# A change to a kernel

A Trainium2 kernel in raw Bass. Each change is traced through the code before it is run; then its result is given, and at the end why.

## The inputs

From the reference program:

~~~python
kernel_name = 'mk_gnn_preln_d4_gnn_r32_d20f0c'
~~~

The reference program's inputs, by name, type and shape:

~~~text
x: float32 [3125, 64]
src: int32 [53125]
dst: int32 [53125]
edge_attr_16: float32 [53125, 16]
edge_attr_64: float32 [53125, 64]
edge_attr_9: float32 [53125, 9]
edge_type_8: int32 [53125]
L0_gnn_W1: float32 [136, 64]
L0_gnn_b1: float32 [64]
L0_gnn_W2: float32 [64, 64]
L0_gnn_b2: float32 [64]
L1_gnn_W: float32 [64, 256]
L1_gnn_W_edge: float32 [16, 256]
L1_gnn_att_src: float32 [4, 64]
L1_gnn_att_dst: float32 [4, 64]
L1_gnn_att_edge: float32 [4, 64]
L1_gnn_bias: float32 [256]
L1_gnn_Wp: float32 [256, 64]
L1_gnn_bp: float32 [64]
L1_gnn_gamma: float32 [64]
L1_gnn_beta: float32 [64]
L2_gnn_W: float32 [64, 64]
L2_gnn_b: float32 [64]
L3_gnn_Wq: float32 [64, 128]
L3_gnn_Cqk: float32 [64, 9, 128]
L3_gnn_Cv: float32 [64, 9, 128]
L3_gnn_k_w1: float32 [64, 64]
L3_gnn_k_b1: float32 [64]
L3_gnn_k_w2: float32 [64, 128]
L3_gnn_k_b2: float32 [128]
L3_gnn_v_w1: float32 [64, 64]
L3_gnn_v_b1: float32 [64]
L3_gnn_v_w2: float32 [64, 128]
L3_gnn_v_b2: float32 [128]
L3_gnn_W_out: float32 [128, 64]
L3_gnn_W_self: float32 [64, 64]
L3_gnn_gamma: float32 [64]
L3_gnn_beta: float32 [64]
~~~

## The kernel

This version passes the check below. Parts that the changes do not touch are left out, as marked.

~~~python
from contextlib import ExitStack
import concourse.bass as bass
from concourse import mybir
F32 = mybir.dt.float32
BF16 = mybir.dt.bfloat16
I32 = mybir.dt.int32
ALU = mybir.AluOpType
ACT = mybir.ActivationFunctionType
AX = mybir.AxisListType
N = 3125
D = 64
E = 53125
PN = 125
NJ = N // PN
W = 128
NT = -(-E // (32 * W)) * 32
EP = NT * W
GT = 4
UG = 8
UT = GT * UG
NI = NT // UT
NW = N + W
# ... lines 23 to 51 left out
def build(nc, A, out):
    with ExitStack() as ctx:
# ... lines 54 to 69 left out
        psum = ctx.enter_context(nc.psum_tensor("psum", [128, 8 * 512], F32))
        bank = [psum[:, b * 512:(b + 1) * 512] for b in range(8)]
# ... lines 72 to 75 left out
        acc = sb("acc", [128, 3, NW])
# ... lines 77 to 109 left out
        with nc.Block() as block:
# ... lines 111 to 151 left out
            def _(dve):
                c = Chain(dve, c_dve)
                c.mark(dve.memset(acc[:], 0.0))
# ... lines 155 to 190 left out
        def transpose_steps(pe, s_t, s_free, src=H):
            for r, (j0, n) in enumerate(rounds(NJ, 4)):
# ... lines 193 to 197 left out
        def transposed_copy_steps(act, s_t, s_free, dst=HT):
            for r, (j0, n) in enumerate(rounds(NJ, 4)):
                act.wait_ge(s_t, r + 1)
                act.activation(dst[0:D, j0 * PN:(j0 + n) * PN], bank[r % 2][0:D, 0:n * PN], ACT.Copy).then_inc(s_free, 1)
        def gather_program(ga, pool, table, width, s_g, s_used, ring=UG, per=1):
            for g in range(NT // GT):
# ... lines 204 to 206 left out
                for t in range(GT):
                    o = ga[:, (k % ring) * GT + t, 0:width]
                    pool.indirect_dma_start(o, None, table, bass.IndirectOffsetOnAxis(
# ... lines 210 to 227 left out
        def bases_of(eng, i, k):
            _, values = nc.values_load_multi_w_load_instructions(
                base_i[0:1, bass.ds(i * UT + k * GT, GT)], engines=[eng.engine], min_val=0, max_val=N - 1,
                skip_runtime_bounds_check_because="a destination is a node")
            return values
        def window_loads(win, eng, i, k, table, width, s_w, s_used, s_step, tiles=range(GT), ring=UG):
            starts = bases_of(eng, i, k)
            wait(eng, s_used, i * UG + (k - ring + 1))
            eng.sem_inc(s_step, 1)
            for t in tiles:
                b = starts[t]
                eng.dma_start(win[:, (k % ring) * GT + t, 0:width], table[bass.ds(b, W), :]).then_inc(s_w[k % ring], 16)
        DR = 4
        def place_load(dl, eng, i, k, s_dl, s_oT, s_step):
            wait(eng, s_oT, i * UG + (k - DR + 1))
            eng.sem_inc(s_step, 1)
            cols = bass.ds((i * UG + k) * GT * W, GT * W)
# ... lines 245 to 248 left out
        def one_hot_ring_step(one, dve, i, k, s_one):
            dve.tensor_tensor(one[:, k * GT:(k + 1) * GT, :], iota_row[:].unsqueeze(1).to_broadcast([128, GT, 128]),
                              dloc[:, bass.ds(i * UT + k * GT, GT)].unsqueeze(2).to_broadcast([128, GT, 128]),
# ... lines 252 to 256 left out
        with nc.Block() as block:
# ... lines 258 to 262 left out
            def _(act):
                ln_std_step(act, n0_var, n0_std, 1)
                transposed_copy_steps(act, n0_t, n0_tc)
                for r, (j0, n) in enumerate(rounds(NJ, 4)):
# ... lines 267 to 270 left out
            def _(pe):
                pe.wait_ge(n0_dve, 8)
                transpose_steps(pe, n0_t, n0_tc)
                for r, (j0, n) in enumerate(rounds(NJ, 4)):
# ... lines 275 to 293 left out
        e0_sp, e0_one, e0_oT, e0_rel, e0_P, e0_pre, e0_ms, e0_S, e0_acc = [sem("e0_" + x) for x in
            ("sp", "one", "oT", "rel", "P", "pre", "ms", "S", "acc")]
# ... lines 296 to 306 left out
        with nc.Block() as block:
# ... lines 308 to 313 left out
            def _(sp):
                def body(i, k):
                    place_load(dl, sp, i, k, e0_dl, e0_oT, e0_sp)
                    cols = bass.ds((i * UG + k) * GT * W, GT * W)
# ... lines 318 to 326 left out
            def _(act):
                def messages(i, k):
# ... lines 329 to 334 left out
                    act.activation(edge_a[:, bass.ds(g * GT, GT), :], P[:, :, D:D + 4], ACT.Copy).then_inc(e0_ms, 1)
# ... lines 336 to 339 left out
            def _(pe):
                def sums(i, k):
                    g = i * UG + k
                    pe.wait_ge(e0_ms, g * 3 + 3)
                    wait(pe, e0_acc, (g - 1) * GT)
                    for t in range(GT):
                        last = pe.matmul(bank[4 + k % 2][0:MS, t * 128:(t + 1) * 128], msg[:, k % 2, t, :], one[:, k * GT + t, :],
                                         start=True, stop=True)
                    last.then_inc(e0_S, 1)
                def body(i, k):
# ... lines 350 to 361 left out
                    if back(i, k, 2):
                        sums(*back(i, k, 2))
                each_group(pe, body)
                sums(NI - 1, UG - 2)
                sums(NI - 1, UG - 1)
            @block.vector
            def _(dve):
                def add_sums(i, k, starts):
                    g = i * UG + k
                    dve.wait_ge(e0_S, g + 1)
                    for t, b in enumerate(starts):
                        wait(dve, e0_acc, g * GT + t)
                        a = acc[0:MS, 0, bass.ds(b, W)]
                        dve.tensor_tensor(a, a, bank[4 + k % 2][0:MS, t * 128:(t + 1) * 128], ALU.add).then_inc(e0_acc, 1)
# ... lines 376 to 382 left out
                def body(i, k):
# ... lines 384 to 390 left out
                    old = back(i, k, 3)
                    if old:
                        starts = bases_of(dve, *old)
                    if before(i, k):
                        with_gathered(*before(i, k))
                    if old:
                        add_sums(*old, starts)
                each_group(dve, body)
                with_gathered(NI - 1, UG - 1)
                for k in range(UG - 3, UG):
                    add_sums(NI - 1, k, bases_of(dve, NI - 1, k))
        layer.close()
        m0_m, m0_dve, m0_f = [sem("m0_" + x) for x in ("m", "dve", "f")]
        with nc.Block() as block:
            @block.tensor
            def _(pe):
                for r, (j0, n) in enumerate(rounds(NJ, 4)):
                    if r >= 2:
                        pe.wait_ge(m0_f, r - 1)
                    for j in range(n):
                        last = pe.matmul(bank[r % 2][0:PN, j * 128:j * 128 + MS], acc[0:MS, 0, (j0 + j) * PN:(j0 + j + 1) * PN],
# ... lines 412 to 414 left out
            def _(dve):
                c = Chain(dve, m0_dve)
                c.link(dve.tensor_tensor(X[:], X[:], H[:], ALU.add))
                for r, (j0, n) in enumerate(rounds(NJ, 4)):
# ... lines 419 to 454 left out
            sems_of["bank"] = psum_bank
# ... lines 456 to 460 left out
        def softmax_dve_0(dve, S, c, c0, heads):
            R = heads * SG
            c.mark(dve.tensor_copy(dsth[:, 0:R].rearrange("p (h t) -> p h t", h=heads), rows_of(dst_f[:, bass.ds(c0, SG)], heads)))
            c.link(dve.tensor_copy(prow[:, 0:heads, 1:SG + 1], rows_of(pl[:, bass.ds(c0, SG)], heads)))
# ... lines 465 to 470 left out
            c.link(dve.tensor_tensor_scan(f1[0:R, :], pen[0:R, 0:128], S["bank"][0:R, 0:128], -BIG, ALU.add, ALU.max))
            dve.sem_inc(S["f1"], 1)
        def softmax_dve_2(dve, S, c, q, c0, heads):
            R = heads * SG
            dve.wait_ge(S["ml"], q + 1)
            c.link(dve.tensor_copy(crow[:, 0:heads, 1:SG + 1], S["bank"][0:1, 256:256 + R].rearrange("p (h t) -> p h t", h=heads)))
            c.link(dve.tensor_tensor_scan(flat(lrow, heads), flat(prow, heads), flat(crow, heads), -BIG, ALU.add, ALU.max))
            c.mark(dve.tensor_copy(crow[:, 0:heads, 0:1], lrow[:, 0:heads, SG:SG + 1]))
            c.link(dve.tensor_tensor(cshift[:, 0:heads, :], lrow[:, 0:heads, 0:SG], rows_of(ql[:, bass.ds(c0, SG)], heads), ALU.add))
# ... lines 480 to 483 left out
            c.link(dve.tensor_copy(ccol[0:R, :], S["bank"][0:R, 384:385]))
            c.link(dve.tensor_tensor_scan(f1[0:R, :], pen[0:R, 0:128], S["bank"][0:R, 0:128], ccol[0:R, 0:1], ALU.add, ALU.max))
# ... lines 486 to 496 left out
        def softmax_pe_0(pe, S, q, heads, scores=am):
# ... lines 498 to 626 left out
        WD = 4 * 64
# ... lines 628 to 645 left out
        HY = WD
        TW = HY + 4
        GW = TW + D
        T1 = dram("T1", [N, GW])
        ytab = acc[0:PN, 1:3, :].rearrange("p a n -> p (a n)")[:, 0:NJ * TW].rearrange("p (j f) -> p j f", f=TW)
# ... lines 651 to 655 left out
        with nc.Block() as block:
            @block.gpsimd
            def _(pool):
                pool.memset(acc[:, 0, :], 0.0).then_inc(n1_p, 1)
# ... lines 660 to 683 left out
            def _(dve):
# ... lines 685 to 699 left out
                c.link(dve.tensor_copy(ytab[:, :, HY:TW], asd[:, :, 0:4]))
# ... lines 701 to 715 left out
                for j in range(1, NJ, 2):
                    dve.wait_ge(n1_y, j + 1)
                    dve.tensor_copy(ytab[:, j, 0:HY], bank[j % 4][0:PN, 0:HY]).then_inc(n1_yo, 1)
                dve.wait_ge(n1_p, 2)
            @block.scalar
            def _(act):
                ln_std_step(act, n1_var, n1_std, 1)
                transposed_copy_steps(act, n1_t, n1_tc)
                for j in range(0, NJ, 2):
                    act.wait_ge(n1_y, j + 1)
                    act.activation(ytab[:, j, 0:HY], bank[j % 4][0:PN, 0:HY], ACT.Copy).then_inc(n1_ye, 1)
            @block.tensor
            def _(pe):
# ... lines 729 to 731 left out
                last.then_inc(n1_pw, 1)
                pe.wait_ge(n1_dve, 15)
                c = Chain(pe, n1_pp)
                for h in range(4):
                    P = slice(64 * (h % 2), 64 * (h % 2) + 64)
                    c.link(pe.matmul(bank[5][0:D, h * D:(h + 1) * D], wT[P, h // 2, :], wp[P, h // 2, :], start=True, stop=True))
                for g in range(2):
                    last = pe.matmul(bank[7][0:PN, 0:D], biasb[:, g, :], wp[:, g, :], start=(g == 0), stop=(g == 1))
                last.then_inc(n1_pw, 1)
                transpose_steps(pe, n1_t, n1_tc)
                pe.wait_ge(n1_tc, len(rounds(NJ, 4)))
                for j in range(NJ):
                    last = pe.matmul(bank[6][0:PN, j * 8:(j + 1) * 8], HT[:, j * PN:(j + 1) * PN],
                                     wsd[:].rearrange("k a h -> k (a h)"), start=True, stop=True)
                last.then_inc(n1_m, 1)
                pe.wait_ge(n1_dve, 17)
                for j in range(NJ):
                    if j >= 4:
                        pe.wait_ge(n1_ye if j % 2 == 0 else n1_yo, (j - 4) // 2 + 1)
                    pe.matmul(bank[j % 4][0:PN, 0:HY], HT[:, j * PN:(j + 1) * PN], ww0[:], start=True, stop=True).then_inc(n1_y, 1)
        layer.close()
        G = NT // GT
        HY = 4 * D
        TW = HY + 4
        CT = 32
        CG = CT // GT
# ... lines 758 to 764 stand in the diff
        e1_w = [sem(f"e1_w{k}") for k in range(UG)]
        e1_dl = [sem(f"e1_dl{k}") for k in range(DR)]
        e1_dr = [sem(f"e1_dr{k}") for k in range(2)]
        (e1_rows, e1_set, e1_oa, e1_one, e1_ta, e1_oT, e1_P, e1_c, e1_al, e1_T, e1_top, e1_r1, e1_x, e1_e, e1_f0, e1_sum, e1_r2,
         e1_rv, e1_rh, e1_ab, e1_B, e1_ex, e1_wy, e1_ms, e1_ml, e1_S, e1_spec, e1_fix, e1_fold, e1_lr, e1_exs, e1_hT, e1_own, e1_acc) = [
            sem("e1_" + x) for x in
            ("rows", "set", "oa", "one", "ta", "oT", "P", "c", "al", "T", "top", "r1", "x", "e", "f0", "sum", "r2",
             "rv", "rh", "ab", "B", "ex", "wy", "ms", "ml", "S", "spec", "fix", "fold", "lr", "exs", "hT", "own", "acc")]
        ga = tmp("ga1", [128, RA * GT, GW])
        gb = acc[:, 1:3, :].rearrange("p a n -> p (a n)")[:, 0:(RG - RA) * GT * GW].rearrange("p (t f) -> p t f", f=GW)
        win = tmp("win1", [128, UT, 24], BF16)
        one = HT_all[:, 0:OR * GT * 128].rearrange("p (t n) -> p t n", n=128)
        oneT = tmp("oneT1", [128, 2, GT * W], BF16)
        dl = tmp("dl1", [128, DR, GT * W], BF16)
        msg = HT_all[:, 1536:1536 + 2 * GT * (D + 4)].rearrange("p (a t f) -> p a t f", a=2, t=GT)
        last_i = tmp("last_i", [128, NT + 1], I32)
        meet = tmp("meet", [128, 3, NT + 1])
        spec = tmp("spec", [128, NT])
        pfirst = tmp("pfirst", [128, NT])
        rows_sg = tmp("rows_sg", [128, 2, 258])
        span = tmp("span", [128, NC])
        gaps = tmp("gaps", [128, 3, CT + 1])
        delta = tmp("delta", [128, CT])
        sel_h = tmp("sel_h", [128, 128])
        sel_o = tmp("sel_o", [128, D + 4])
        lr = tmp("lr", [128, 2, 128])
# ... lines 791 to 813 left out
        def rows_of_group(g, a, b):
            k = g % RG
            return ga[:, k * GT:(k + 1) * GT, a:b] if k < RA else gb[:, (k - RA) * GT:(k - RA + 1) * GT, a:b]
# ... lines 817 to 819 left out
        with nc.Block() as block:
            @block.gpsimd
            def _(pool):
                for g in range(G):
# ... lines 824 to 826 left out
                    for t in range(GT):
                        pool.indirect_dma_start(rows_of_group(g, 0, GW)[:, t, :], None, T1, bass.IndirectOffsetOnAxis(
                            ap=src_i[:, g * GT + t:g * GT + t + 1], axis=0)).then_inc(e1_g[g % RG], 16)
            @block.sync
            def _(sp):
# ... lines 832 to 838 left out
                for g in range(G):
# ... lines 840 to 843 left out
                    starts = bases_of(sp, g // UG, g % UG)
                    if g >= UG:
                        sp.wait_ge(e1_P, g - UG + 1)
                    for t in range(GT):
                        sp.dma_start(win[:, g % UG * GT + t, :], T1W[bass.ds(starts[t], W), :]).then_inc(e1_w[g % UG], 16)
# ... lines 849 to 851 left out
            def _(act):
                def places(g):
                    act.wait_ge(e1_dl[g % DR], (g // DR + 1) * 16)
                    if g >= 2:
                        act.wait_ge(e1_P, g - 1)
                    o = oneT[:, g % 2, :]
                    act.activation(o, dl[:, g % DR, :], ACT.Abs, bias=iota_p[:, 0:1], scale=-1.0).then_inc(e1_ta, 1)
                    act.wait_ge(e1_ta, g + 1)
                    act.activation(o, o, ACT.Relu, bias=ones_c[:, 0:1], scale=-1.0).then_inc(e1_oT, 1)
                def one_hots(g):
                    if g >= OR:
                        act.wait_ge(e1_S, g - OR + 1)
                    t0 = g % OR * GT
                    for t in range(GT):
                        act.activation(one[:, t0 + t, :], iota_row[:], ACT.Abs, bias=dloc[:, g * GT + t:g * GT + t + 1],
                                       scale=-1.0).then_inc(e1_oa, 1)
                    act.wait_ge(e1_oa, (g + 1) * GT)
                    o = one[:, t0:t0 + GT, :]
                    act.activation(o, o, ACT.Relu, bias=ones_c[:, 0:1], scale=-1.0).then_inc(e1_one, 1)
                def loop_weights(g):
                    c, t0 = g // CG, g % CG * GT
                    act.wait_ge(e1_ex, c + 1)
                    if g >= 2:
                        act.wait_ge(e1_S, g - 1)
                    act.activation(msg[:, g % 2, :, D:D + 4], hrow(ex1[:, c % 2, 1, :])[:, :, t0:t0 + GT].rearrange("p h t -> p t h"),
                                   ACT.Copy).then_inc(e1_ml, 1)
                def exponents(c):
                    act.wait_ge(e1_x, c + 1)
                    act.activation(wt, wt, ACT.Exp).then_inc(e1_e, 1)
                    act.activation(tiny[:, 2:3], tiny[:, 1:2], ACT.Exp).then_inc(e1_f0, 1)
                def back_on_edges(c):
                    act.wait_ge(e1_B, c + 1)
                    if c >= 2:
                        act.wait_ge(e1_ms, (c - 1) * CG)
                        act.wait_ge(e1_ml, (c - 1) * CG)
                    act.activation(ex1[:, c % 2].rearrange("p a r -> p (a r)"), lt[:, 256:512], ACT.Copy).then_inc(e1_ex, 1)
                def rows_out(c):
                    act.wait_ge(e1_T, c + 1)
                    if c:
# ... lines 891 to 909 stand in the diff
                    pe.wait_ge(e1_oT, g + 1)
                    pe.wait_ge(e1_w[g % UG], (g // UG + 1) * 64)
                    c, t0 = g // CG, g % CG * GT
                    if g % CG == 0 and c >= 2:
                        pe.wait_ge(e1_al, c - 1)
                    for t in range(GT):
                        for q in range(3):
                            last = pe.matmul(bank[c % 2][:, (t0 + t) * 8:(t0 + t + 1) * 8], oneT[:, g % 2, t * W:(t + 1) * W],
                                             win[:, g % UG * GT + t, q * 8:(q + 1) * 8], start=q == 0, stop=q == 2)
                    last.then_inc(e1_P, 1)
                def sums(g):
                    c = g // CG
                    pe.wait_ge(e1_ms, g + 1)
                    pe.wait_ge(e1_ml, g + 1)
                    pe.wait_ge(e1_one, g + 1)
                    if g >= 2:
                        pe.wait_ge(e1_acc, (g - 1) * GT)
                    for t in range(GT):
                        last = pe.matmul(bank[4 + g % 2][0:D + 4, t * 128:(t + 1) * 128], msg[:, g % 2, t, :],
                                         one[:, g % OR * GT + t, :], start=True, stop=True)
                    last.then_inc(e1_S, 1)
                    if g % CG == 0:
                        pe.wait_ge(e1_exs, c + 1)
                        if c >= 2:
                            pe.wait_ge(e1_fix, c - 1)
                    for t in range(GT):
                        at = g % CG * GT + t
                        last = pe.matmul(part_of(c), exs[:, c % 2, at::CT], rows_of_group(g, TW, GW)[:, t, :], start=at == 0, stop=at == CT - 1)
                    last.then_inc(e1_spec, 1)
                def logits_in_rows(c):
                    pe.wait_ge(e1_al, c + 1)
                    if c:
                        pe.wait_ge(e1_ex, c)
                    pe.transpose(lt[:, 0:128], lg[:, 0, :], ident[:])
                    pe.transpose(lt[:, 128:256], lg[:, 1, :], ident[:]).then_inc(e1_T, 1)
                def tops_in_rows(c):
                    pe.wait_ge(e1_top, c + 1)
                    pe.matmul(rb[:, 0:2 * CT], sel_h[:], diag[:].rearrange("p a t -> p (a t)"), start=True, stop=True).then_inc(e1_r1, 1)
                def sums_in_rows(c):
                    pe.wait_ge(e1_sum, c + 1)
                    pe.matmul(rb[:, 0:2 * CT], sel_h[:], diag[:].rearrange("p a t -> p (a t)"), start=True, stop=True).then_inc(e1_r2, 1)
                def carried_weights(c):
                    pe.wait_ge(e1_rv, c + 1)
                    pe.matmul(rb[0:D + 4, 128:130], sel_o[:], rv[:], start=True, stop=True).then_inc(e1_rh, 1)
                def weights_on_edges(c):
                    pe.wait_ge(e1_ab, c + 1)
                    pe.transpose(lt[:, 256:384], ab[:, 0, :], ident[:])
                    pe.transpose(lt[:, 384:512], ab[:, 1, :], ident[:]).then_inc(e1_B, 1)
                def turned(c):
                    pe.wait_ge(e1_fix, c)
                    pe.transpose(rb[0:D, 256:260], ratio[:], ident[0:4, 0:4]).then_inc(e1_fold, 1)
                def projected(c):
                    pe.wait_ge(e1_hT, c)
                    for h in range(4):
                        last = pe.matmul(rb[0:D, 264:265], ww0[:, h * D:(h + 1) * D], heldT[:, h:h + 1], start=h == 0, stop=h == 3)
                    last.then_inc(e1_own, 1)
                pe.wait_ge(e1_set, 3)
# ... lines 967 to 990 stand in the diff
                acc_n = [0]
                def constants():
                    dve.memset(last_i[:, 0:1], -2).then_inc(e1_set, 1)
                    k.mark(dve.memset(meet[:], 0.0))
                    k.mark(dve.memset(sel_o[:], 0.0))
                    k.mark(dve.memset(fwd[:, 0, CT:CT + 1], -BIG))
                    k.mark(dve.memset(fwd[:, 1, CT:CT + 1], 0.0))
                    k.mark(dve.memset(bwd[:, 0, CT:CT + 1], -BIG))
                    k.mark(dve.memset(bwd[:, 1, CT:CT + 1], 0.0))
                    k.mark(dve.memset(held[:], 0.0))
                    dve.memset(ones_c[:], 1.0).then_inc(e1_set, 1)
                    heads = ident[:].rearrange("p (h t) -> p h t", h=4)
                    k.mark(dve.tensor_reduce(delta[:], ident[:].rearrange("p (h t) -> p t h", h=4), AX.X, ALU.add))
                    k.link(dve.tensor_reduce(tiny[:, 0:4], heads, AX.X, ALU.add))
                    k.mark(dve.tensor_copy(sel_h[:].rearrange("p (h t) -> p h t", h=4), tiny[:, 0:4].unsqueeze(2).to_broadcast([128, 4, CT])))
                    for a in (0, D):
                        k.mark(dve.tensor_copy(sel_o[:, a:a + 4].unsqueeze(2), heads[:, :, 0:1]))
                    k.mark(dve.tensor_scalar(pfirst[:], first[:], -1.0, BIG, ALU.add, ALU.mult))
                    dve.wait_ge(e1_rows, 16)
                    k.mark(dve.tensor_tensor(meet[:, 0, 0:NT], last_i[:, 1:NT + 1], last_i[:, 0:NT], ALU.is_equal))
                    k.mark(dve.tensor_tensor(meet[:, 1, 0:NT], base_i[:], last_i[:, 0:NT], ALU.is_equal))
                    k.mark(dve.tensor_tensor(meet[:, 2, 0:NT - 1], base_i[:, 0:NT - 1], base_i[:, 1:NT], ALU.is_equal))
                    k.mark(dve.tensor_tensor(span[:], base_i[:, 0:NT:CT], last_i[:, CT:NT + 1:CT], ALU.is_equal))
                    ends = last_i[:, CT:NT + 1:CT].unsqueeze(2).to_broadcast([128, NC, CT])
                    k.link(dve.tensor_tensor(spec[:].rearrange("p (c t) -> p c t", c=NC), dst_i[:].rearrange("p (c t) -> p c t", c=NC),
                                             ends, ALU.is_equal))
                    dve.sem_inc(e1_set, 1)
                def logits(c):
# ... lines 1019 to 1027 left out
                    while g < (c + 1) * CG:
# ... lines 1029 to 1031 left out
                        y = ga[:, k0 * GT:(k0 + n) * GT, HY:HY + 4] if k0 < RA else gb[:, (k0 - RA) * GT:(k0 - RA + n) * GT, HY:HY + 4]
# ... lines 1033 to 1089 left out
                                                  ALU.mult, ALU.add))
                    k.mark(dve.tensor_tensor(edge[:, 0, :], fwd[:, 1, 0:CT], meet[:, 1, t0:t0 + CT], ALU.mult))
                    k.link(dve.tensor_tensor(edge[:, 1, :], bwd[:, 1, 1:CT + 1], meet[:, 1, t0 + 1:t0 + CT + 1], ALU.mult))
                    k.mark(dve.tensor_copy(tiny[:, 3:4], edge[:, 0, 0:1]))
                    dve.wait_ge(e1_c, k.n)
                    at_own_row()
                    k.link(dve.tensor_tensor_scan(scan[:, 0, :], same_of(c)[:, 0:128], top[:], ecol[:, 0:1], ALU.mult, ALU.add))
                    k.link(dve.tensor_tensor(ecol[:, 1:2], ecol[:, 1:2], scan[:, 0, 127:128], ALU.add))
                    k.link(dve.tensor_tensor_scan(full[:, ::-1], gap_of(c)[:, 128:0:-1], scan[:, 0, ::-1], ecol[:, 1:2], ALU.add, ALU.max))
                    k.link(dve.reciprocal(full[:], full[:]))
                    k.link(dve.tensor_tensor(ab, wt, full[:].unsqueeze(1).to_broadcast([128, 2, 128]), ALU.mult))
                    dve.sem_inc(e1_ab, 1)
                def carried(c):
                    t0 = c * CT
                    k.link(dve.tensor_tensor(tiny[:, 4:5], tiny[:, 3:4], bwd[:, 1, 0:1], ALU.add))
                    k.link(dve.reciprocal(tiny[:, 4:5], tiny[:, 4:5]))
                    k.mark(dve.scalar_tensor_tensor(rv[:, 0:1], tiny[:, 3:4], tiny[:, 4:5], meet[:, 1, t0:t0 + 1], ALU.mult, ALU.subtract))
                    k.link(dve.scalar_tensor_tensor(rv[:, 1:2], tiny[:, 3:4], tiny[:, 4:5], span[:, c:c + 1], ALU.mult, ALU.mult))
                    dve.sem_inc(e1_rv, 1)
                def ratios(c):
                    dve.wait_ge(e1_rh, c + 1)
                    k.link(dve.tensor_copy(rho[:, c % 2, :], rb[0:D + 4, 128:130]))
                def hold(c):
                    dve.wait_ge(e1_spec, c * CG)
                    k.link(dve.scalar_tensor_tensor(held[:], held[:], rho[0:4, (c - 1) % 2, 1:2], part_of(c - 1), ALU.mult, ALU.add))
                    k.link(dve.tensor_scalar(ratio[:], held[:], rho[0:4, c % 2, 0:1], None, ALU.mult))
                    dve.sem_inc(e1_fix, 1)
# ... lines 1117 to 1124 stand in the diff
                    k.mark(dve.tensor_tensor(a, a, rb[0:D, 264:265], ALU.add))
                    a = acc[D:D + 4, 0, bass.ds(start, 1)]
                    k.mark(dve.scalar_tensor_tensor(a, a, rho[D:D + 4, c % 2, 0:1], a, ALU.mult, ALU.add))
                    dve.wait_ge(e1_c, k.n)
                def weigh(g):
                    c, t0 = g // CG, g % CG * GT
                    dve.wait_ge(e1_ex, c + 1)
                    if g % CG == 0:
                        if c >= 2:
                            dve.wait_ge(e1_spec, (c - 1) * CG)
                        dve.tensor_tensor(hrow(exs[:, c % 2, :]), hrow(ex1[:, c % 2, 0, :]),
                                          spec[:, c * CT:(c + 1) * CT].unsqueeze(1).to_broadcast([128, 4, CT]), ALU.mult).then_inc(e1_exs, 1)
# ... lines 1137 to 1163 stand in the diff
                        tops(c)
                    if x % CG == 2 and soft:
                        highest(c)
                    if x % CG == 3 and soft:
                        sums_of_rows(c)
                    if x % CG == 4 and soft:
                        weights(c)
                    if x % CG == 5 and soft:
# ... lines 1172 to 1185 stand in the diff
        la = tmp("la", [PN, NJ, 4])
        yl = tmp("yl", [PN, 2, 4, D])
        m1_t, m1_dve, m1_la, m1_y, m1_act = [sem("m1_" + x) for x in ("t", "dve", "la", "y", "act")]
        m1_var, m1_std = sem("m1_var"), sem("m1_std")
        XC = tmp("m1_XC", [PN, NJ, D])
        yn = tmp("m1_yn", [PN, NJ, D])
        tab = tmp("m1_tab", [PN, NJ, 2 * D])
        ELU = 2 + 4 * len(rounds(NJ, 4))
        own = lambda j0, n: ytab[:, j0:j0 + n, 0:HY].rearrange("p j (h o) -> p j h o", h=4)
        with nc.Block() as block:
            @block.tensor
            def _(pe):
                for r, (j0, n) in enumerate(rounds(NJ, 4)):
                    if r >= 2:
                        pe.wait_ge(m1_la, r - 1)
                    for j in range(n):
                        last = pe.transpose(bank[r % 2][0:PN, j * 128:j * 128 + D + 4], acc[0:D + 4, 0, (j0 + j) * PN:(j0 + j + 1) * PN],
                                            ident[0:D + 4, 0:D + 4])
                    last.then_inc(m1_t, 1)
            @block.sync
            def _(sp):
                for r, (j0, n) in enumerate(rounds(NJ, 4)):
                    sp.dma_start(ytab[:, j0:j0 + n, :], T1.rearrange("(j p) f -> p j f", p=PN)[:, j0:j0 + n, 0:HY]).then_inc(m1_l[r], 16)
            @block.gpsimd
            def _(pool):
                for r, (j0, n) in enumerate(rounds(NJ, 4)):
                    pool.wait_ge(m1_la, r + 1)
                    pool.wait_ge(m1_l[r], 16)
                    y = own(j0, n)
                    pool.tensor_tensor(y, y, la[:, j0:j0 + n, :].unsqueeze(3).to_broadcast([PN, n, 4, D]), ALU.mult).then_inc(m1_y, 1)
            @block.vector
            def _(dve):
                c = Chain(dve, m1_dve)
                c.link(dve.tensor_scalar(st[:, 6, :], cnt[:], 0.0, None, ALU.is_equal))
                def with_loops(r):
                    j0, n = rounds(NJ, 4)[r]
                    dve.wait_ge(m1_y, r + 1)
                    c.link(dve.tensor_reduce(yl[:, r % 2, 0:n, :], own(j0, n).rearrange("p j h o -> p j o h"), AX.X, ALU.add))
                    c.link(dve.tensor_tensor(XC[:, j0:j0 + n, :], XC[:, j0:j0 + n, :], yl[:, r % 2, 0:n, :], ALU.add))
                for r, (j0, n) in enumerate(rounds(NJ, 4)):
# ... lines 1226 to 1265 left out
        with nc.Block() as block:
            @block.gpsimd
            def _(pool):
                pool.memset(w2kv[:], 0.0).then_inc(n2_z, 1)
                pool.memset(acc[:, 0, :], 0.0).then_inc(n2_z, 1)
# ... lines 1271 to 1315 left out
        e2_pad, e2_one, e2_S, e2_acc, e2_H, e2_h, e2_W, e2_v, e2_sp = [sem("e2_" + x) for x in
            ("pad", "one", "S", "acc", "H", "h", "W", "v", "sp")]
# ... lines 1318 to 1323 left out
        with nc.Block() as block:
# ... lines 1325 to 1328 left out
            def _(sp):
                def body(i, k):
# ... lines 1331 to 1333 left out
                    sp.dma_start(ef[0:D, k % ER, :], A["ea64"][:, bass.ds(g * GT * W, GT * W)]).then_inc(e2_e[k % ER], 16)
# ... lines 1335 to 1367 left out
            def _(act):
# ... lines 1369 to 1375 left out
                def store(i, k):
# ... lines 1377 to 1379 left out
                    act.dma_start(WKV[:, bass.ds(g * GT * 2 * F, GT * 2 * F)], wkvo[:, k % ER, :]).then_inc(e2_o[k % ER], 16)
# ... lines 1381 to 1384 left out
            def _(dve):
# ... lines 1386 to 1393 left out
                def add_sums(i, k):
                    g = i * UG + k
                    starts = bases_of(dve, i, k)
                    dve.wait_ge(e2_S, g + 1)
                    for t, b in enumerate(starts):
                        wait(dve, e2_acc, g * GT + t)
                        half = slice(t % 2 * D, t % 2 * D + D)
                        a = acc[half, 0, bass.ds(b, W)]
                        dve.tensor_tensor(a, a, bank[k % 2][half, t * 128:(t + 1) * 128], ALU.add).then_inc(e2_acc, 1)
                def body(i, k):
# ... lines 1404 to 1406 left out
                    if before(i, k):
                        add_sums(*before(i, k))
# ... lines 1409 to 1411 left out
                add_sums(NI - 1, UG - 1)
# ... lines 1413 to 1416 left out
        with nc.Block() as block:
            @block.tensor
            def _(pe):
                for r, (j0, n) in enumerate(rounds(NJ, 4)):
                    if r >= 2:
                        pe.wait_ge(m2_dve, r - 1)
                    for j in range(n):
                        cols = slice((j0 + j) * PN, (j0 + j + 1) * PN)
                        o = bank[r % 2][0:PN, j * D:(j + 1) * D]
                        pe.matmul(o, acc[:, 0, cols], w2t[:], start=True, stop=False)
# ... lines 1427 to 1429 left out
            def _(dve):
                c = Chain(dve, m2_dve)
                for r, (j0, n) in enumerate(rounds(NJ, 4)):
# ... lines 1433 to 1454 left out
        with nc.Block() as block:
# ... lines 1456 to 1476 left out
            def _(pool):
# ... lines 1478 to 1487 left out
                pool.memset(acc[:, 0:2, :], 0.0).then_inc(n3_p, 1)
# ... lines 1489 to 1497 left out
            def _(act):
                ln_std_step(act, n3_var, n3_std, 1)
                transposed_copy_steps(act, n3_t, n3_tc)
                for r, (j0, n) in enumerate(rounds(NJ, 4)):
# ... lines 1502 to 1505 left out
            def _(pe):
# ... lines 1507 to 1509 left out
                for r, (j0, n) in enumerate(rounds(NJ, 4)):
# ... lines 1511 to 1524 left out
        (e3_one, e3_oa, e3_oT, e3_ta, e3_X, e3_z, e3_Q, e3_q, e3_wq, e3_V, e3_ev, e3_s, e3_S, e3_acc, e3_M, e3_Mx, e3_i,
         e3_pad, e3_sp) = [sem("e3_" + x) for x in
            ("one", "oa", "oT", "ta", "X", "z", "Q", "q", "wq", "V", "ev", "s", "S", "acc", "M", "Mx", "i", "pad", "sp")]
# ... lines 1528 to 1530 left out
        SUMS = 8
# ... lines 1532 to 1546 left out
        oneT = acc[:, 2, 0:2 * GT * W].rearrange("p (a e) -> p a e", a=2)
        qs = acc[:, 2, 2 * GT * W:4 * GT * W].rearrange("p (a e) -> p a e", a=2)
        win = acc[:, 2, 4 * GT * W:4 * GT * W + WR * GT * F].rearrange("p (t f) -> p t f", f=F)
# ... lines 1550 to 1561 left out
        with nc.Block() as block:
            @block.gpsimd
            def _(pool):
# ... lines 1565 to 1571 left out
                for g in range(groups):
                    if g >= GR:
                        pool.wait_ge(e3_X, g - GR + 1)
                    for t in range(GT):
                        pool.indirect_dma_start(ga[:, (g % GR) * GT + t, :], None, XX, bass.IndirectOffsetOnAxis(
# ... lines 1577 to 1582 left out
            def _(sp):
                def weights_load(i, k):
# ... lines 1585 to 1589 left out
                    sp.dma_start(wkv[:, k % 2].rearrange("p t f -> p (t f)"),
                                 WKV[:, bass.ds(g * GT * 2 * F, GT * 2 * F)]).then_inc(e3_n[k % 2], 16)
                def body(i, k):
                    if lag(i, k, 0):
                        g = i * UG + k
                        cols = bass.ds(g * GT * W, GT * W)
# ... lines 1596 to 1608 left out
            def _(act):
# ... lines 1610 to 1614 left out
                def places(i, k):
                    g = i * UG + k
                    act.wait_ge(e3_dl[k % 2], i * (UG // 2 * 16) + (k // 2 + 1) * 16)
                    wait(act, e3_Q, g - 1)
                    o = oneT[:, k % 2, :]
                    act.activation(o, dl[:, k % 2, :], ACT.Abs, bias=iota_p[:, 0:1], scale=-1.0).then_inc(e3_ta, 1)
                    act.wait_ge(e3_ta, g + 1)
                    act.activation(o, o, ACT.Relu, bias=ones_c[:, 0:1], scale=-1.0).then_inc(e3_oT, 1)
                def one_hots(i, k):
# ... lines 1624 to 1626 left out
                    for t in range(GT):
                        act.activation(one[:, t0 + t, :], iota_row[:], ACT.Abs, bias=dloc[:, bass.ds(i * UT + k * GT + t, 1)],
# ... lines 1629 to 1644 left out
                def body(i, k):
# ... lines 1646 to 1650 left out
                    if lag(i, k, 0):
                        places(i, k)
# ... lines 1653 to 1664 left out
            def _(pe):
                def sums(i, k, half):
                    g = i * UG + k
                    if half == 0:
                        pe.wait_ge(e3_M, g + 1)
                        pe.wait_ge(e3_Mx, g * 4 + 4)
                        pe.wait_ge(e3_acc, SPARE + g * 8)
                    else:
                        pe.wait_ge(e3_acc, SPARE + (g * 8 + 4))
                    for t in range(2 * half, 2 * half + 2):
                        o = (t % 2) * 256
                        pe.matmul(bank[6][:, o:o + 128], M3[:, k % 2, t, :], one[:, k % OR * GT + t, :], start=True, stop=True)
                        last = pe.matmul(bank[6][:, o + 128:o + 256], D3[:, k % 2, t, :], ob[:, k % 2, t * W:(t + 1) * W],
                                         start=True, stop=True)
                    last.then_inc(e3_S, 1)
# ... lines 1680 to 1705 left out
                def body(i, k):
# ... lines 1707 to 1710 left out
                    kv, old = lag(i, k, 1), lag(i, k, SUMS)
# ... lines 1712 to 1717 left out
                    for t in range(GT):
                        if kv:
                            products(*kv, t)
                        if old and t == 0:
                            sums(*old, 0)
                        if old and t == 2:
                            sums(*old, 1)
# ... lines 1725 to 1736 left out
            def _(dve):
# ... lines 1738 to 1772 left out
                def add_sums(i, k, half, starts):
                    g = i * UG + k
                    s, kk = k // KG, k % KG
                    dve.wait_ge(S3["ex"], (i * 2 + s) * 2 + 2)
                    for t in range(2 * half, 2 * half + 2):
                        b = starts[t]
                        dve.wait_ge(e3_acc, SPARE + (g * 8 + 2 * t))
                        a = acc[:, 0:2, bass.ds(b, 1)]
                        dve.tensor_tensor(a, a, fac[:, s, 0:2, kk * GT + t:kk * GT + t + 1], ALU.mult).then_inc(e3_acc, 1)
                        dve.wait_ge(e3_acc, SPARE + (g * 8 + 2 * t + 1))
                        if t == 2 * half:
                            dve.wait_ge(e3_S, SPARE + g * 2 + (half + 1))
                        a = acc[:, 0:2, bass.ds(b, W)]
                        dve.tensor_tensor(a, a, bank[6][:, (t % 2) * 256:(t % 2 + 1) * 256].rearrange("p (r n) -> p r n", r=2),
                                          ALU.add).then_inc(e3_acc, 1)
                def exponents(c, q, s):
                    m = softmax_dve_4(dve, S3, c, q, 8)
                    dve.tensor_tensor(ex[:, s, 0, :], am3[:, s], m, ALU.subtract).then_inc(S3["less"], 1)
                    dve.wait_ge(S3["less"], q + 1)
                    dve.sem_inc(S3["sub"], 1)
                def fill(c, s):
                    if c is None:
                        return 1
                    c.link(dve.tensor_copy(exf[:], ex[:, s, 0, :]))
                def body(i, k):
                    p1, p2 = soft_1(i, k), soft_2(i, k)
                    ev, old, val = lag(i, k, 2), lag(i, k, SUMS), lag(i, k, SUMS - 1)
                    if old:
                        starts = bases_of(dve, *old)
# ... lines 1802 to 1818 left out
                    if old:
                        add_sums(*old, 0, starts)
                    if p1:
                        softmax_dve_2(dve, S3, c, q, c0, 8)
                    if p2:
                        exponents(c, q, s)
                    if old:
                        add_sums(*old, 1, starts)
# ... lines 1827 to 1843 left out
        with nc.Block() as block:
            @block.vector
            def _(dve):
                c = Chain(dve, m3_r)
                for n, (a, w) in enumerate(CH):
# ... lines 1849 to 1852 left out
                    dve.tensor_tensor(acc[:, 0, a:a + w], acc[:, 0, a:a + w], r, ALU.mult).then_inc(m3_u, 1)
# ... lines 1854 to 1864 left out
                for r, (j0, n) in enumerate(rounds(NJ, 4)):
# ... lines 1866 to 1869 left out
            def _(pe):
                pe.wait_ge(m3_s, 32)
                def denominators(n):
# ... lines 1873 to 1875 left out
                    pe.matmul(bank[n % 2][:, 0:w], sel_b[:], acc[0:24, 1, a:a + w], start=True, stop=True).then_inc(m3_b, 1)
                denominators(0)
                for n, (a, w) in enumerate(CH):
# ... lines 1879 to 1884 left out
                    pe.matmul(bank[2 + n % 2][0:D, 0:w], w_out[:], acc[:, 0, a:a + w], start=False, stop=True).then_inc(m3_m, 1)
                pe.wait_ge(m3_dve, 7)
                for r, (j0, n) in enumerate(rounds(NJ, 4)):
# ... lines 1888 to 1894 left out
            def _(act):
                for n, (a, w) in enumerate(CH):
# ... lines 1897 to 1904 left out
            def _(sp):
# ... lines 1906 to 1908 left out
                for r, (j0, n) in enumerate(rounds(NJ, 4)):
# ... lines 1910 to 1939 left out
~~~

## The check

Each version is built for the chip and then run in the instruction-level simulator with its race detector on. The run must end, and the outputs must be finite and agree with the reference within bounds. A version can fail by a data race, a semaphore race, a deadlock, NaN or inf, wrong values, a read of memory that it has not written, or a refusal by the build. The simulator fills memory that was never written with NaN and refuses most reads of bytes that still belong to an earlier tile.

## Change 1, to the kernel above

~~~diff
--- before.py
+++ after.py
@@ -758,7 +758,7 @@
         NC = NT // CT
         RG = 19
         RA = 14
-        WEIGH = CG + 5
+        WEIGH = CG + 6
         SCATTER = WEIGH + 1
         OR = 3
         e1_g = [sem(f"e1_g{k}") for k in range(RG)]
@@ -891,19 +891,20 @@
                         act.wait_ge(e1_x, c)
                     act.activation(lr[:].rearrange("p a e -> p (a e)"), lt[:, 0:256], ACT.Copy).then_inc(e1_lr, 1)
                 act.wait_ge(e1_set, 2)
-                for x in range(G + SCATTER + 1):
+                for x in range(-1, G + SCATTER + 1):
                     c = x // CG - 1
-                    if x < G:
-                        places(x)
+                    soft = 0 <= c < NC
+                    if x % CG == 1 and soft:
+                        rows_out(c)
+                    if x % CG == 3 and soft:
+                        exponents(c)
+                    if x % CG == 5 and soft:
+                        back_on_edges(c)
+                    if x + 1 < G:
+                        places(x + 1)
                     if 0 <= x - WEIGH < G:
                         one_hots(x - WEIGH)
                         loop_weights(x - WEIGH)
-                    if x % CG == 0 and 0 <= c < NC:
-                        rows_out(c)
-                    if x % CG == 2 and 0 <= c < NC:
-                        exponents(c)
-                    if x % CG == 4 and 0 <= c < NC:
-                        back_on_edges(c)
             @block.tensor
             def _(pe):
                 def logits(g):
@@ -967,24 +968,24 @@
                 for x in range(G + SCATTER + 1):
                     c = x // CG - 1
                     soft = 0 <= c < NC
+                    if x % CG == 1 and soft:
+                        logits_in_rows(c)
+                    if x % CG == 2 and soft:
+                        tops_in_rows(c)
+                    if x % CG == 4 and soft:
+                        sums_in_rows(c)
+                    if x % CG == 5 and soft:
+                        weights_on_edges(c)
+                    if x % CG == 6 and soft:
+                        carried_weights(c)
+                    if x % CG == 0 and 0 < c - 1 < NC:
+                        turned(c - 1)
+                    if x % CG == 1 and 0 < c - 1 < NC:
+                        projected(c - 1)
+                    if 0 <= x - SCATTER < G:
+                        sums(x - SCATTER)
                     if x < G:
                         logits(x)
-                    if 0 <= x - SCATTER < G:
-                        sums(x - SCATTER)
-                    if x % CG == 0 and soft:
-                        logits_in_rows(c)
-                    if x % CG == 1 and soft:
-                        tops_in_rows(c)
-                    if x % CG == 3 and soft:
-                        sums_in_rows(c)
-                    if x % CG == 4 and soft:
-                        weights_on_edges(c)
-                    if x % CG == 5 and soft:
-                        carried_weights(c)
-                    if x % CG == 6 and soft and c:
-                        turned(c)
-                    if x % CG == 7 and soft and c:
-                        projected(c)
             @block.vector
             def _(dve):
                 k = Chain(dve, e1_c)
@@ -1117,8 +1118,7 @@
                 def turn(c):
                     dve.wait_ge(e1_fold, c)
                     dve.tensor_copy(heldT[:], rb[0:D, 256:260]).then_inc(e1_hT, 1)
-                def settle(c):
-                    start = bases_of(dve, c * CG // UG, c * CG % UG)[0]
+                def settle(c, start):
                     dve.wait_ge(e1_own, c)
                     dve.wait_ge(e1_acc, acc_n[0])
                     a = acc[0:D, 0, bass.ds(start, 1)]
@@ -1137,27 +1137,47 @@
                     y = rows_of_group(g, 0, HY).rearrange("p t (h c) -> p t h c", h=4)
                     w = hrow(ex1[:, c % 2, 0, :])[:, :, t0:t0 + GT].rearrange("p h t -> p t h")
                     dve.tensor_tensor(y, y, w.unsqueeze(3).to_broadcast([128, GT, 4, D]), ALU.mult).then_inc(e1_wy, 1)
+                def halve(g):
+                    y = rows_of_group(g, 0, HY).rearrange("p t (h c) -> p t h c", h=4)
                     dve.wait_ge(e1_wy, 2 * g + 1)
                     dve.tensor_tensor(y[:, :, 0:2, :], y[:, :, 0:2, :], y[:, :, 2:4, :], ALU.add).then_inc(e1_wy, 1)
+                def message(g):
+                    y = rows_of_group(g, 0, HY).rearrange("p t (h c) -> p t h c", h=4)
                     dve.wait_ge(e1_wy, 2 * g + 2)
                     if g >= 2:
                         dve.wait_ge(e1_S, g - 1)
                     dve.tensor_tensor(msg[:, g % 2, :, 0:D], y[:, :, 0, :], y[:, :, 1, :], ALU.add).then_inc(e1_ms, 1)
-                def add_sums(g):
-                    starts = bases_of(dve, g // UG, g % UG)
-                    dve.wait_ge(e1_S, g + 1)
-                    for t, b in enumerate(starts):
-                        if acc_n[0]:
-                            dve.wait_ge(e1_acc, acc_n[0])
-                        a = acc[0:D + 4, 0, bass.ds(b, W)]
-                        dve.tensor_tensor(a, a, bank[4 + g % 2][0:D + 4, t * 128:(t + 1) * 128], ALU.add).then_inc(e1_acc, 1)
-                        acc_n[0] += 1
+                def add_sums(g, t, starts):
+                    if t == 0:
+                        dve.wait_ge(e1_S, g + 1)
+                    if acc_n[0]:
+                        dve.wait_ge(e1_acc, acc_n[0])
+                    a = acc[0:D + 4, 0, bass.ds(starts[t], W)]
+                    dve.tensor_tensor(a, a, bank[4 + g % 2][0:D + 4, t * 128:(t + 1) * 128], ALU.add).then_inc(e1_acc, 1)
+                    acc_n[0] += 1
                 constants()
                 for x in range(G + SCATTER + 1):
                     c = x // CG - 1
                     soft = 0 <= c < NC
-                    if 0 <= x - WEIGH < G:
-                        weigh(x - WEIGH)
+                    new = x - WEIGH if 0 <= x - WEIGH < G else None
+                    old = x - SCATTER if 0 <= x - SCATTER < G else None
+                    settled = x % CG == 1 and 0 < c - 1 < NC
+                    if new is not None:
+                        weigh(new)
+                    if old is not None:
+                        starts = bases_of(dve, old // UG, old % UG)
+                    if settled:
+                        own = bases_of(dve, (c - 1) * CG // UG, (c - 1) * CG % UG)[0]
+                    if old is not None:
+                        add_sums(old, 0, starts)
+                    if new is not None:
+                        halve(new)
+                    if old is not None:
+                        add_sums(old, 1, starts)
+                    if new is not None:
+                        message(new)
+                    if old is not None:
+                        add_sums(old, 2, starts)
                     if x % CG == 0 and soft:
                         logits(c)
                     if x % CG == 1 and soft:
@@ -1172,14 +1192,14 @@
                         carried(c)
                     if x % CG == 6 and soft:
                         ratios(c)
-                        if c:
-                            hold(c)
                     if x % CG == 7 and soft and c:
-                        turn(c)
+                        hold(c)
                     if x % CG == 0 and 0 < c - 1 < NC:
-                        settle(c - 1)
-                    if 0 <= x - SCATTER < G:
-                        add_sums(x - SCATTER)
+                        turn(c - 1)
+                    if settled:
+                        settle(c - 1, own)
+                    if old is not None:
+                        add_sums(old, 3, starts)
         layer.close()
         ytab = tmp("m1_y", [PN, NJ, HY])
         m1_l = [sem(f"m1_l{r}") for r in range(len(rounds(NJ, 4)))]
~~~

### Trace

1. Hunks in order.
 - Constants: `WEIGH = CG + 6`, so SCATTER is one more.
 - ACT loop: starts at x = -1. `rows_out`, `exponents` and `back_on_edges` move to x%CG = 1, 3, 5, ahead of `places(x + 1)`. Buffers oneT, lr, wt, ex1.
 - PE loop: softmax helpers run first and one step later. `turned` and `projected` move to x%CG = 0 and 1 of the next block. Banks lt, rb, parts.
 - `settle` takes `start` as a parameter.
 - `weigh` splits into `weigh`, `halve`, `message`. `add_sums` goes tile by tile. Semaphores e1_wy, e1_ms, e1_acc.
 - DVE loop: pieces interleaved. `hold` at 7, `turn` at 0, `settle` at 1 after `tops`.

2. Constants. E/4096 rounds up to 13, so NT = 416, G = 104, CG = 8, NC = 13, WEIGH = 14, SCATTER = 15. The loops end at x = 119. The last `sums(103)` runs at x = 118, the last `settle(12)` at x = 113. All groups fit.

3. Does ACT's earlier `places` deadlock? At x = -1, c = -2, so only `places(0)` runs. At x, `places(x+1)` waits `e1_P` >= x, which is PE `logits(x-1)` at PE step x-1. That needs `e1_oT` >= x, from ACT step x-2. Middle trip x = 40: `places(41)` waits e1_P 40 from `logits(39)`, and `logits(39)` needs `places(39)` from ACT step 38. This is acyclic. oneT slot g%2 is reused only after group g-2 has been consumed.

4. Softmax chain, block c, steps relative to 8(c+1).
 - DVE `logits(c)` at 0 gives e1_al, and PE `logits_in_rows` follows at 1.
 - ACT `rows_out` at 1 gives e1_lr for DVE `tops` at 1.
 - PE `tops_in_rows` at 2, DVE `highest` at 2, ACT `exponents` at 3, DVE `sums_of_rows` at 3.
 - PE `sums_in_rows` at 4, DVE `weights` at 4, PE `weights_on_edges` and ACT `back_on_edges` at 5.
 - DVE `weigh(8c)` falls at x = 8c+14, relative step 6, and waits `e1_ex` >= c+1, met at 5.
 The bodies of `tops` and `highest` are left out. The placement follows the waits `e1_top` and `e1_r1`. No cycle appears.

5. Sums ring. `sums(g)` at PE step g+15 waits e1_ms, e1_ml and e1_one for g, produced by DVE and ACT at step g+14. It also waits `e1_acc` >= (g-1)*4. Group g-2 gives its fourth add at DVE step g+13, in `add_sums(old, 3, ...)`. So bank 4+g%2 is free before it is overwritten. `message(g)` waits e1_S g-1, from PE step g+13. These close.

6. e1_wy: `weigh(g)` makes it 2g+1, `halve` waits that and makes 2g+2, and `message` waits that. The interleaved adds touch acc and banks 4/5 only. `add_sums` waits `acc_n[0]` before each add, so overlapping windows of acc are ordered.

7. Gather ring RG = 19: the slot of group 8c+7 needs group 8c-12 finished, at PE step 8c+3, ahead of DVE `logits(c)` at 8c+8. The gather's own wait is left out. The printed dates leave room.

8. `hold(c)` at relative 7 waits e1_spec 8c. `sums(8c-1)` runs at PE x = 8c+14, relative 6. PE `sums(8c)` at relative 7 waits `e1_fix` >= c-1, given a block earlier. `ratio` is read by `turned(c)` at 8(c+2) and rewritten by `hold(c+1)` at 8(c+2)+7, after `turn(c)` waited e1_fold. `heldT` is protected by `settle` waiting e1_own. rho[c%2] is rewritten two blocks later. These hold.

9. Does the later `settle` change the values? `settle(c)` now runs after tiles 0 to 2 of group 8c+2. Its first add commutes with those adds. The second operation scales `acc[D:D+4]` at the first row, so current-block contributions might matter. Groups 8c and 8c+1 were already in acc at the old point, and `pfirst` suggests that the loop weight sits only on a row's first edge. The mask code is left out. No new value fault is established.

10. rb's bank is shared by several columns: `rb[:, 0:2 * CT]`, 128:130, 256:260, 264:265. Who orders PE writes against DVE reads of this bank? `turned(c-1)` at step 0 waits e1_fix, after `ratios` read rb. `projected(c-1)` waits e1_hT, after `turn` read rb. `sums_in_rows` waits e1_sum, which follows `highest`. `carried_weights` waits e1_rv, which follows `weights`. All are ordered.

11. The remaining pair is `settle(c-1)` reading `rb[0:D, 264:265]` and `tops_in_rows(c)` writing `rb[:, 0:2 * CT]`. First occurrence: x = 25, c = 2. DVE runs `tops(2)`, which yields e1_top = 3, and only afterwards `settle(1, own)`, which waits e1_own 1 and e1_acc and then reads rb. PE at x = 25 does `logits_in_rows(2)`, `projected(1)`, `sums(10)`, `logits(25)`; at x = 26 it begins with `pe.wait_ge(e1_top, c + 1)` and the matmul into rb. Does another PE wait cover the read of `settle`? `sums(10)` waits e1_acc 36, from groups up to 8, finished at DVE step 23. `logits(25)` waits e1_oT and e1_w only. `tops_in_rows` waits e1_top alone. Nothing on PE waits for the `k.mark` of `settle`.

12. Before the change `settle(c-1)` stood at x%CG = 0 and ended with `dve.wait_ge(e1_c, k.n)`, before `tops(c)` raised e1_top. That order is gone. The columns differ (0 to 63 against 264), but both are in one bank and partitions 0 to 63 overlap, so quadrants 0 and 1 are shared. The Trainium skill's PSUM page says a TensorE write against a VectorE read in one bank and quadrant collides even at disjoint columns, and that guarding must be by bank. Timing makes it close: PE tends to sit on e1_top, and the read by `settle` is DVE's next datapath operation after that increment.

13. Is rb perhaps spread over banks? Its assignment is left out. The slices reach 264 columns in one view, within 512, which suits a single bank. `logits_in_rows` waits e1_ex, the read of lt 256:512, before writing lt 0:256, so the kernel guards by bank.

14. Other new places: `own` and `starts` are loaded before use, under those names, and new operands keep their old shapes and memories. In the last block (c = 13) `tops` does not run, so the conflict occurs for c = 2 to 12.

15. Weighing: no deadlock, no unwritten read and no illegal operand found. The value question stays minor. The unordered PE write of rb by `tops_in_rows(c)` beside the rb read of `settle(c-1)` is first met at x = 25 and 26. The forecast is a bank conflict reported as a race, with residual doubt on the unseen body of `tops` and the placing of rb.

Verdict before the run: it fails with a data race (chance of passing: 17 in 100).

### Result

The version failed with a data race.

~~~text
PsumBankConflict: PSUM bank conflict (core 0): DVE READ(psum) and the earlier PE WRITE(psum) both use PSUM bank 3, partitions 0-31, and nothing orders them: the earlier instruction is PE instruction #1828 and engine DVE is only synchronized with PE instructions through #1811.
Prior Instruction I-11398 :  PE Matmult wait:S[e1_top]>=3 out=[dt.float32@psum_set+1536:[[4096, 128], [1, 64]]] in=[dt.float32@diag_set:[[64, 128], [1, 64]], dt.float32@sel_h_set:[[128, 128], [1, 128]]] start_tensor_calc=True stop_tensor_calc=True tile_size=(128, 128) tile_position=(0, 0)  update:S[e1_r1]++1
Current Instruction I-14587 : DVE TensorTensor out=[dt.float32@acc_set:R[DVE_tmp_14590][[9759, 64], [1, 1]]] in=[dt.float32@acc_set:R[DVE_tmp_14590][[9759, 64], [1, 1]], dt.float32@psum_set+1800:[[4096, 64], [1, 1]]] op=AluOpType.add  update:S[e1_c]++1
~~~

## Trying a fix

Steps 11 and 12 found this fault. `psum_set+1536` is the start of `rb` in bank 3, and `psum_set+1800` is column 264, read by `settle(1, own)`. The PE matmul behind `e1_top` >= 3 is `tops_in_rows(2)`. The repair must finish `settle(c - 1, own)` before `tops(c)` raises `e1_top`; its closing `e1_c` wait already supplies that.

~~~diff
--- before.py
+++ after.py
@@ -1181,4 +1181,6 @@
                     if x % CG == 0 and soft:
                         logits(c)
+                    if settled:
+                        settle(c - 1, own)
                     if x % CG == 1 and soft:
                         tops(c)
@@ -1197,6 +1199,4 @@
                     if x % CG == 0 and 0 < c - 1 < NC:
                         turn(c - 1)
-                    if settled:
-                        settle(c - 1, own)
                     if old is not None:
                         add_sums(old, 3, starts)
~~~

`settle` ends with a wait on `e1_c`, so its read of `rb` is complete before `tops(c)` lets `tops_in_rows(c)` write. Its `e1_own` comes from `projected(c - 1)`, which PE reaches without `e1_top` of block c, so no deadlock should arise. The adds into acc stay on the same sides of `settle`. What remains is a later fault hidden behind the first one, perhaps in a left-out line or in the final values; that risk looks small. Chance of passing: 87 in 100.

The patched version passed the check.

The run confirms that finishing `settle` before `tops(c)` orders the accesses, and that no second fault follows; the patched version was not run on a chip. The patch cures the fault. It gives up one overlap: DVE's work in `tops(c)` now also waits for `e1_own`, although only PE's write in `tops_in_rows(c)` needed the read of `settle` to be done. The try's "must finish" is therefore too strict: a PE wait before that write, on a semaphore raised by that read, would also order the two. `settle` stays at x%CG = 1, after `add_sums(old, 2, starts)`, so the interleaving is kept.

## Why change 1 failed

Two engines' accesses to one PSUM bank and quadrant need an order even where their columns are disjoint; the rule is from the Trainium skill's PSUM page. Before the change, `settle` ran a step ahead of `tops(c)`, and its closing `dve.wait_ge(e1_c, k.n)` completed the read first. The change put it after `tops(c)`, so PE could write rb on `e1_top` with that read still to come.

A chip would be exposed: the page measured PSUM_COLLISION and wrong reads when such accesses overlap. Whether these two overlap in time was not run.

The trace in hindsight. Steps 11 and 12 decided it, and they hold. The result settles step 13's doubt: the two accesses to rb are in one bank, bank 3.

Step 10's "All are ordered" holds for the pairs it lists; it does not cover settle's read of 264:265 against the next block's `rb[:, 0:2 * CT]` write, which step 11 takes up as the remaining pair.

Step 11's count holds: `sums(10)` waits (10-1)*4 = 36, adds of groups 0 to 8, the last at DVE step 8+15 = 23.

Steps 4, 7, 9 and 13 rested partly on left-out lines: the body of `tops`, the gather's wait, the masks and rb's assignment. Step 9's value doubt is eased by the patched version passing, since that version, like the failing one, settles after `add_sums(old, 2, starts)` and before `add_sums(old, 3, starts)`.

To carry over. When an access to a PSUM bank is moved past the semaphore increment that releases another engine's access to that bank, check for a remaining wait by bank and quadrant, even where the columns are disjoint.
